# A change to a kernel

A Trainium2 kernel in raw Bass. Each change is traced through the code before it is run; then its result is given, and at the end why.

## The inputs

From the reference program:

~~~python
kernel_name = 'mk_early_fusion_d2_tok_img256_r4_d71518'
~~~

The reference program's inputs, by name, type and shape:

~~~text
x: float32 [16, 3, 128, 128]
txt: float32 [16, 128, 64]
L0_tok_W: float32 [64, 768]
L0_tok_b: float32 [64]
L0_attn_Wq: float32 [512, 64]
L0_attn_Wk: float32 [64, 64]
L0_attn_Wv: float32 [64, 64]
L0_attn_Wo: float32 [64, 512]
L0_ffn_Wg: float32 [64, 8]
L0_ffn_bg: float32 [8]
L0_ffn_W1: float32 [8, 64, 128]
L0_ffn_b1: float32 [8, 128]
L0_ffn_W2: float32 [8, 128, 64]
L0_ffn_b2: float32 [8, 64]
L1_attn_slow_W: float32 [1296, 64]
L1_attn_out_W: float32 [64, 256]
L1_attn_ln_g: float32 [64]
L1_attn_ln_b: float32 [64]
L1_ffn_attention_mask: float32 [8, 1, 1, 1024]
L1_ffn_wr: float32 [64, 1]
L1_ffn_br: float32 [1]
L1_ffn_w1: float32 [64, 256]
L1_ffn_b1: float32 [256]
L1_ffn_w2: float32 [256, 64]
L1_ffn_b2: float32 [64]
~~~

## The kernel

This version passes the check below. Parts that the changes do not touch are left out, as marked.

~~~python
import concourse.bass as bass
from concourse import mybir
from contextlib import ExitStack
F32 = mybir.dt.float32
F32R = mybir.dt.float32r
ALU = mybir.AluOpType
ACT = mybir.ActivationFunctionType
AXL = mybir.AxisListType
IMAGES, CHANNELS, SIDE, PATCH = 16, 3, 128, 16
GRID = SIDE // PATCH
D = 64
SEQ = GRID * GRID + 128
P = 128
TILES = IMAGES * SEQ // P
HEADS = 8
PAIRS = HEADS // 2
EXPERTS, HIDDEN = 8, 128
DH = 32
UNITS = 12
BOTH = 2 * UNITS
ROW = BOTH * DH
FFN_HIDDEN = 256
KEPT = SEQ // 2 - 1
EPS = 1e-5
def token_mixer_kernel(nc, x, txt, tok_W, tok_b, Wq, Wk, Wv, Wo, Wg, bg, W1, b1, W2, b2, slow_W, out_W,
                       ln_g, ln_b, wr, br, w1, fb1, w2, fb2, out):
    ctx = ExitStack()
    with ctx:
        ps = ctx.enter_context(nc.psum_tensor("ps", [P, 8, 512], F32))
        class Place:
            def __init__(self):
                self.stack = ExitStack()
            def __call__(self, name, shape, dtype=F32):
                return self.stack.enter_context(nc.sbuf_tensor(name, shape, dtype))
# ... lines 35 to 38 left out
        ident = sb("ident", [P, P])
        stat = sb("stat", [P, 2, TILES])
        slowT = sb("slowT", [D, HEADS, 162])
        WoutT = sb("WoutT", [P, 2, D])
# ... lines 43 to 105 left out
        fast = Place()
        KK = fast("keys", [P, IMAGES, ROW])[:, :, :]
        UU = fast("values", [P, IMAGES, ROW])[:, :, :]
        prod = fast("prod", [P, IMAGES, ROW])[:, :, :]
        o_tok = prod[:, 0:2, :].rearrange("p a r -> p (a r)").rearrange("p (t d) -> p t d", d=D)
        xT = fast("xT", [D, TILES * P])
        gram = fast("gram", [P, IMAGES, BOTH])
        coef = fast("coef", [P, IMAGES, BOTH])
        QE = fast("QE", [P, UNITS, 2, DH])
        relu_qk = fast("relu_qk", [P, UNITS, 2 * DH])
        exp_qk = fast("exp_qk", [P, UNITS, 2 * DH])
        beta = [fast(f"beta{i}", [P, UNITS, 2]) for i in range(2)]
        top = fast("top", [P, UNITS])
        rk_top = fast("rk_top", [P, UNITS])
        ksum = fast("ksum", [P, BOTH])
        qsum = fast("qsum", [P, BOTH])
        hs = [fast(f"hs{i}", [P, UNITS, DH]) for i in range(2)]
        hsT = fast("hsT", [P, 2, SEQ])
# ... lines 124 to 140 left out
        def sem(name):
            return ctx.enter_context(nc.semaphore(name))
# ... lines 143 to 149 left out
        vec = sem("vec")
# ... lines 151 to 161 left out
        proj_ready, raw_ready, rk_in, rk_exp, pre_used, hs_ready, soft_in, soft_exp, hsT_ready, hsT_evac, mixo_ready, mixo_used = (
            sem(n) for n in ("proj_ready", "raw_ready", "rk_in", "rk_exp", "pre_used", "hs_ready", "soft_in",
                             "soft_exp", "hsT_ready", "hsT_evac", "mixo_ready", "mixo_used"))
        wcol_ready, rank_vec, fup_ready, fgelu_done, fdown_ready, fy_vec, out_ready, stored = (
            sem(n) for n in ("wcol_ready", "rank_vec", "fup_ready", "fgelu_done", "fdown_ready", "fy_vec",
                             "out_ready", "stored"))
        fy_free = sem("fy_free")
        def wait(eng, s, value):
            if not (isinstance(value, int) and value <= 0):
                eng.wait_ge(s, value)
        def in_range(s):
            return not isinstance(s, int) or 0 <= s < IMAGES
        def attention_loop(eng, step):
            for s in range(4):
                step(s, s % 2, s // 2)
            with eng.Fori(2, IMAGES // 2 - 1) as q:
                for e in range(2):
                    step(q * 2 + e, e, q)
            for s in range(IMAGES - 2, IMAGES + 2):
                step(s, s % 2, s // 2)
        class Steps:
            def __init__(self, eng, s):
                self.eng, self.s, self.base, self.n = eng, s, 0, 0
            def then(self, ins):
                ins.then_inc(self.s, 1)
                self.n += 1
                self.eng.wait_ge(self.s, self.base + self.n)
        SLOW_BANKS = (0, 1, 4)
        SCALE = float(D // HEADS) ** -0.5
        def chunk(n):
            return (2 * (n // 3) - n % 3) % 3
        def columns(n, half):
            hd, r = 2 * (n // 3) + half, (n % 3 + half) % 3
            return (8 * r + hd - chunk(n)) // 3
        units = ps[:, 0:6, 0:324].rearrange("p b (s f) -> p b s f", s=2)
        def bs(a):
            return a.rearrange("p (b s) f -> p b s f", s=2)
        def f32(a):
            return a.bitcast(F32)
        block = ctx.enter_context(nc.Block())
        @block.sync
        def _(sp):
# ... lines 204 to 209 left out
            for half in range(2):
                rows_ = slice(D * half, D * half + D)
                sp.dma_start(W1_raw[rows_, :, :], W1.rearrange("e d k -> d e k")).then_inc(ld_moe, 16)
                sp.dma_start(fraw[rows_, FWG:FWG + EXPERTS], Wg).then_inc(ld_moe, 16)
                sp.dma_start(wr_raw[rows_, :], wr).then_inc(ld_moe, 16)
                sp.dma_start(fraw[rows_, FW1:FW1 + FFN_HIDDEN], w1).then_inc(ld_moe, 16)
# ... lines 216 to 223 left out
        def _(pool):
            pool.memset(ident[:, :], 0.0).then_inc(ident_set, 1)
            pool.wait_ge(ident_set, 1)
            pool.affine_select(out=ident[:, :], in_=ident[:, :], compare_op=ALU.not_equal, fill=1.0, base=0,
                               pattern=[[-1, P]], channel_multiplier=1).then_inc(ident_set, 1)
            for c in range(8):
                pool.dma_start(b2rep[8 * c:8 * c + 8, :], b2).then_inc(ld_rep, 16)
            for dst, src in ((bg_sb, bg), (tokb_sb, tok_b), (g_sb, ln_g), (b_sb, ln_b), (br_sb, br), (fb2_sb, fb2)):
                pool.dma_start(dst[:, :], src.partition_broadcast(P)).then_inc(ld_bias, 16)
            pool.wait_ge(ld_rep, 8 * 16)
            pool.tensor_copy(b2blk[:, :, :], b2rep[:, :].unsqueeze(1).to_broadcast([D, 8, D])).then_inc(b2_set, 1)
            pool.wait_ge(b2_set, 1)
            pool.affine_select(out=b2blk[:, :, :], in_=b2blk[:, :, :], compare_op=ALU.is_ge, fill=0.0, base=0,
                               pattern=[[-8, 8], [0, D]], channel_multiplier=1).then_inc(b2_set, 1)
            pool.wait_ge(b2_set, 2)
            pool.affine_select(out=b2blk[:, :, :], in_=b2blk[:, :, :], compare_op=ALU.is_ge, fill=0.0, base=7,
                               pattern=[[8, 8], [0, D]], channel_multiplier=-1).then_inc(b2_set, 1)
            pool.wait_ge(norm_ready, 4)
            masks = Steps(pool, masks_set)
            masks.then(pool.memset(earlier[:, :, :], 1.0))
            for rows_, k, base in ((slice(0, P), 0, 0), (slice(0, D), 1, P), (slice(D, P), 1, 0), (slice(0, P), 2, D)):
# ... lines 245 to 248 left out
        def _(act):
            for half in range(2):
                act.dma_start(Wq_raw[:, :, half, :], Wq.rearrange("(h k) c -> k h c", k=D)).then_inc(ld_attn, 16)
                act.dma_start(Wv_raw[:, half, :], Wv).then_inc(ld_attn, 16)
            act.dma_start(Wk_raw[:, :], Wk).then_inc(ld_attn, 16)
            act.dma_start(Wo_raw[:, :], Wo).then_inc(ld_attn, 16)
# ... lines 255 to 287 left out
            def std(k):
                act.wait_ge(var_ready, k + 1)
                act.activation(stat[:, 1, :], stat[:, 1, :], ACT.Sqrt).then_inc(std_ready, 1)
            def split_xT(k, high):
                for c in range(6):
                    act.wait_ge(tr_ready, 6 * k + c + 1)
                    act.activation(high[:, 512 * c:512 * c + 512], ps[:, c, :], ACT.Copy).then_inc(tr_evac_a, 1)
            std(0)
            split_xT(0, xTH)
            def q_halves(b, e):
                wait(act, score_ready, b * 6 - 6)
                for i in range(PAIRS):
                    act.wait_ge(qp_ready, b * 4 + (i + 1))
                    act.activation(Qs[e][:, 3 * i:3 * i + 3, :, :].rearrange("p r h u -> p h r u"),
                                   ps[:, i % 2, 0:2 * SEQ].rearrange("p (h r u) -> p h r u", h=2, r=3), ACT.Copy)\
                       .then_inc(q_high, 1)
            def exps(b, e):
                wait(act, g_ready, b - 1)
                wait(act, wos_ready, b - 1)
                for m in range(6):
                    act.wait_ge(max_ready, b * 6 + m + 1)
                    for s in range(2):
                        n = 2 * m + s
                        act.activation(probs[e][:, n, :], ps[:, 2 + m % 3, SEQ * s:SEQ * s + SEQ], ACT.Exp,
                                       bias=negmax[e][:, n:n + 1], accum_out=rowsum[e][:, n:n + 1]).then_inc(exp_done, 1)
            def evacuate_g(b, e):
                act.wait_ge(g_ready, b + 1)
                wait(act, mix_ready, b - 1)
                act.activation(Glo[e][:, :, :], ps[:, 6, 0:SEQ], ACT.Copy).then_inc(g_evac, 1)
                act.activation(Ghi[e][:, :, :], ps[0:D, 6, SEQ:2 * SEQ], ACT.Copy).then_inc(g_evac, 1)
            def attention_step(s, e, q):
                if in_range(s + 1):
                    q_halves(s + 1, 1 - e)
                if in_range(s):
                    exps(s, e)
                if in_range(s - 1):
                    evacuate_g(s - 1, 1 - e)
# ... lines 325 to 329 left out
            for c in range(3):
                act.activation(maskT[:, c, :], ps[0:D, 1, P * c:P * c + P], ACT.Copy).then_inc(maskT_evac, 1)
            with act.Fori(0, 6) as ch:
                for e in range(EXPERTS):
                    act.wait_ge(up_ready, ch * 8 + e + 1)
                    act.wait_ge(down_done, ch * 8 + (e - 2 if e >= 4 else 1))
                    act.activation(hid[e % 4], ps[:, e % 2, :], ACT.Gelu, bias=b1T[:, e:e + 1]).then_inc(gelu_done, 1)
            std(2)
            std(3)
            for c in range(0, 6, 2):
                act.wait_ge(tr_ready, 12 + c + 1)
                act.activation(xT[:, 512 * c:512 * c + 512], ps[0:D, c, :], ACT.Copy).then_inc(tr_evac_a, 1)
            def pre(t):
                act.wait_ge(proj_ready, t + 1)
                kt = KK[:, t, :].rearrange("p (u c d) -> p u c d", c=2, d=DH)
                ut = UU[:, t, :].rearrange("p (u f) -> p u f", f=2 * DH)
                act.activation(bs(kt[:, :, 1, :]), units[:, :, :, 64:96], ACT.Copy).then_inc(raw_ready, 1)
                act.activation(bs(ut), units[:, :, :, 96:160], ACT.Copy).then_inc(raw_ready, 1)
                wait(act, pre_used, t)
                act.activation(bs(relu_qk[:, :, :]), units[:, :, :, 0:64], ACT.Relu).then_inc(raw_ready, 1)
                act.activation(bs(exp_qk[:, :, :]), units[:, :, :, 0:64], ACT.Exp).then_inc(raw_ready, 1)
                act.activation(bs(beta[t % 2][:, :, :]), units[:, :, :, 160:162], ACT.Exp, scale=-1.0).then_inc(raw_ready, 1)
            def rk_softmax(t):
                act.wait_ge(rk_in, t + 1)
                kt = KK[:, t, :].rearrange("p (u c d) -> p u c d", c=2, d=DH)[:, :, 1, :]
                act.activation(kt, kt, ACT.Exp).then_inc(rk_exp, 1)
            pre(0)
            rk_softmax(0)
            for t in range(IMAGES):
                if t + 1 < IMAGES:
                    pre(t + 1)
                    act.wait_ge(soft_in, t + 1)
                    act.activation(QE[:, :, 1, :], QE[:, :, 1, :], ACT.Exp).then_inc(soft_exp, 1)
                    rk_softmax(t + 1)
                act.wait_ge(hsT_ready, t + 1)
                wait(act, mixo_ready, t)
                act.activation(hsT[:, :, 0:P], ps[:, 6, 0:2 * P].rearrange("p (c n) -> p c n", c=2), ACT.Copy)\
                   .then_inc(hsT_evac, 1)
                act.activation(hsT[:, :, P:SEQ], ps[:, 6, 2 * P:3 * P].rearrange("p (c n) -> p c n", c=2), ACT.Copy)\
                   .then_inc(hsT_evac, 1)
            std(4)
            split_xT(3, xTH3)
            with act.Fori(0, 3) as c2:
# ... lines 373 to 380 left out
        def _(pe):
            def mm(o, lhsT, rhs, start=True, stop=True):
                return pe.matmul(o, lhsT, rhs, start=start, stop=stop)
            def tr(o, in_):
                k = in_.shape[0]
                return pe.transpose(o, in_, ident[0:k, 0:k])
            def mm_split(o, lhsT, high, low):
                mm(o, lhsT, high, stop=False)
                return mm(o, lhsT, low, start=False)
# ... lines 390 to 428 left out
            def transpose_x(k, src, rows_):
                pe.wait_ge(norm_ready, k + 1)
                for t in range(TILES):
                    last = tr(ps[0:rows_, t // 4, P * (t % 4):P * (t % 4) + P], src[:, t])
                    if t % 4 == 3:
                        last.then_inc(tr_ready, 1)
            transpose_x(0, xn, P)
            pe.wait_ge(tr_evac_v, 6)
            def queries(b, e):
                high, low = (x_[:, bass.ds(b * SEQ, SEQ)].rearrange("c (u r) -> c r u", r=3) for x_ in (xTH, xTL))
                for i in range(PAIRS):
                    wait(pe, qp_evac, b * 4 + (i - 1))
                    mm_split(ps[:, i % 2, 0:SEQ], Nh[:, 2 * i, :], high, low)
                    mm_split(ps[:, i % 2, SEQ:SEQ + P], Nh[:, 2 * i + 1, :], high[:, 1:3, :], low[:, 1:3, :])
                    mm_split(ps[:, i % 2, SEQ + P:2 * SEQ], Nh[:, 2 * i + 1, :], high[:, 0:1, :], low[:, 0:1, :]).then_inc(qp_ready, 1)
            def scores(b, e):
                high, low = (x_[:, bass.ds(b * SEQ, SEQ)].rearrange("c (o j) -> c j o", j=3) for x_ in (xTH, xTL))
                for m in range(6):
                    pe.wait_ge(qp_evac, b * 4 + ((2 * m + 1) // 3 + 1))
                    wait(pe, exp_done, b * 12 + (2 * m - 4))
                    for s in range(2):
                        last = mm_split(ps[:, 2 + m % 3, SEQ * s:SEQ * s + SEQ], Qs[e][:, 2 * m + s, :, :], high, low)
                    last.then_inc(score_ready, 1)
            def values(b):
                wait(pe, v_evac, b * 3)
                mm_split(ps[:, 5, 0:SEQ], WvT[:, :], xTH[:, bass.ds(b * SEQ, SEQ)], xTL[:, bass.ds(b * SEQ, SEQ)]).then_inc(v_ready, 1)
            def mix(b, e):
                pe.wait_ge(g_evac, b * 2 + 2)
                pe.wait_ge(v_evac, b * 3 + 3)
                wait(pe, mix_used, b * 2)
                mm(ps[:, 7, 0:SEQ], Vlo[e][:, :, :], Glo[e][:, :, :], stop=False)
                mm(ps[:, 7, 0:SEQ], Vhi[e][:, :, :], Ghi[e][:, :, :], start=False).then_inc(mix_ready, 1)
# ... lines 461 to 500 left out
            def up(ch, e):
                mm_split(ps[:, e % 2, :], W1s[:, e, :], xTH[:, bass.ds(ch * 512, 512)], xTL[:, bass.ds(ch * 512, 512)])\
                    .then_inc(up_ready, 1)
            def down(ch, e):
                pe.wait_ge(gelu_done, ch * 8 + (e + 1))
                if e == 0:
                    pe.wait_ge(y_used, ch * 4 + 1)
                for s in range(4):
                    last = mm(ps[:, 2 + s, D * e:D * e + D], hid[e % 4][:, P * s:P * s + P], W2_sb[:, e, :])
                last.then_inc(down_done, 1)
            def experts(ch, more):
                for e in range(EXPERTS):
                    down(ch, e)
                    if e + 2 < EXPERTS:
                        up(ch, e + 2)
                    elif more:
                        up(ch + 1, e + 2 - EXPERTS)
# ... lines 518 to 524 left out
            pe.wait_ge(tr_evac_a, 12 + 3)
            pe.wait_ge(tr_evac_v, 12 + 3)
            def project(t):
                wait(pe, raw_ready, 5 * t)
                for b in range(4):
                    mm(ps[:, b, 0:324], xT[:, SEQ * t:SEQ * t + P], slowT[:, 2 * b:2 * b + 2, :])
                for b in range(2):
                    for half in range(2):
                        last = mm(ps[D * half:D * half + D, 4 + b, 0:324], xT[:, SEQ * t + P:SEQ * t + SEQ],
                                  slowT[:, 4 * half + 2 * b:4 * half + 2 * b + 2, :])
                last.then_inc(proj_ready, 1)
            project(0)
            for t in range(IMAGES):
                if t + 1 < IMAGES:
                    project(t + 1)
                pe.wait_ge(hs_ready, t + 1)
                wait(pe, hsT_evac, 2 * t)
                for c in range(3):
                    last = tr(ps[:, 6, P * c:P * c + P], hs[t % 2][:, 4 * c:4 * c + 4, :])
                last.then_inc(hsT_ready, 1)
                pe.wait_ge(hsT_evac, 2 * t + 2)
                wait(pe, mixo_used, 2 * t)
                if t % 2 == 0:
                    parts = ((ps[:, 7, 0:D], 0, P), (ps[0:D, 7, D:2 * D], P, SEQ))
                else:
                    parts = ((ps[D:P, 7, 0:D], 0, D), (ps[:, 7, D:2 * D], D, SEQ))
                for o, c0, c1 in parts:
                    for c in range(2):
                        last = mm(o, hsT[:, c, c0:c1], WoutT[:, c, :], start=(c == 0), stop=(c == 1))
                last.then_inc(mixo_ready, 1)
            transpose_x(3, xn, P)
            pe.wait_ge(tr_evac_v, 15 + 6)
            pe.wait_ge(ld_ffn, 16)
            for c in range(6):
# ... lines 559 to 562 left out
            def fup(ch, e):
                for a in range(2):
                    mm_split(ps[:, 2 * e + a, :], fsplit[:, FW1 + P * a:FW1 + P * a + P], xTH3[:, bass.ds(ch * 512, 512)],
                             xTL3[:, bass.ds(ch * 512, 512)]).then_inc(fup_ready, 1)
            def fdown(ch, e, c2):
                pe.wait_ge(fgelu_done, ch * 2 + 2)
                pe.wait_ge(fy_free, c2 * 2 + 1)
                for s in range(4):
                    for a in range(2):
                        last = mm(ps[:, 4 + e, D * s:D * s + D], fhid[e][:, a, P * s:P * s + P], w2_sb[:, a, :],
                                  start=(a == 0), stop=(a == 1))
                last.then_inc(fdown_ready, 1)
# ... lines 575 to 583 left out
        def _(dve):
# ... lines 585 to 608 left out
            def spread(a):
                return a.unsqueeze(2).to_broadcast([P, TILES, D])
            def layer_norm(k, src, dst, cen, sq):
                st.then(dve.tensor_reduce(stat[:, 0, :], src, axis=AXL.X, op=ALU.add))
                st.then(dve.tensor_scalar(stat[:, 0, :], stat[:, 0, :], 1.0 / D, None, ALU.mult))
                st.then(dve.tensor_tensor(cen, src, spread(stat[:, 0, :]), ALU.subtract))
                st.then(dve.tensor_tensor(sq, cen, cen, ALU.mult))
                st.then(dve.tensor_reduce(stat[:, 1, :], sq, axis=AXL.X, op=ALU.add))
                dve.tensor_scalar(stat[:, 1, :], stat[:, 1, :], 1.0 / D, EPS, ALU.mult, ALU.add).then_inc(var_ready, 1)
                dve.wait_ge(std_ready, k + 1)
                st.then(dve.reciprocal(stat[:, 0, :], stat[:, 1, :]))
                scale = spread(stat[:, 0, :])
                for i in range(2 if len(dst.shape) == 4 else 1):
                    st.then(dve.tensor_tensor(dst[:, :, i, :] if len(dst.shape) == 4 else dst, cen, scale, ALU.mult))
            def split_xT(k, seen, high, low):
                for c in range(6):
                    dve.wait_ge(tr_evac_a, seen + c + 1)
                    dve.tensor_tensor(low[:, 512 * c:512 * c + 512], ps[:, c, :], f32(high[:, 512 * c:512 * c + 512]),
                                      ALU.subtract).then_inc(tr_evac_v, 1)
# ... lines 628 to 630 left out
            def q_halves(b, e):
                for i in range(PAIRS):
                    dve.wait_ge(q_high, b * 4 + (i + 1))
                    to = Qs[e][lo, 3 * i:3 * i + 3, :, :].rearrange("p r h u -> p h r u")
                    dve.tensor_tensor(to, ps[lo, i % 2, 0:2 * SEQ].rearrange("p (h r u) -> p h r u", h=2, r=3), f32(to),
                                      ALU.subtract).then_inc(qp_evac, 1)
            def maxima(b, e):
                wait(dve, exp_done, b * 12 - 12)
                for m in range(6):
                    dve.wait_ge(score_ready, b * 6 + m + 1)
                    dve.tensor_reduce(negmax[e][:, 2 * m:2 * m + 2],
                                      ps[:, 2 + m % 3, 0:2 * SEQ].rearrange("p (h s) -> p h s", h=2), axis=AXL.X,
                                      op=ALU.max, negate=True).then_inc(max_ready, 1)
            def evacuate_v(b, e):
                dve.wait_ge(v_ready, b + 1)
                wait(dve, mix_ready, b - 1)
                for dst, p0, c in ((Vlo[e][0:D, :, :], 0, 0), (Vlo[e][D:P, :, :], D, 1), (Vhi[e][:, :, :], 0, 2)):
                    dve.tensor_copy(dst, ps[p0:p0 + D, 5, D * c:D * c + D].unsqueeze(1).to_broadcast([D, 2, D])).then_inc(v_evac, 1)
            def scale_weights(b, e):
                dve.wait_ge(exp_done, b * 12 + 12)
                wait(dve, wos_ready, b)
                dve.reciprocal(rinv[:, :], rowsum[e][:, :]).then_inc(rinv_set, 1)
                dve.wait_ge(rinv_set, b + 1)
                wait(dve, g_ready, b - 1)
                dve.tensor_tensor(WoS[e][:, :, :], WoT[:, :, :], rinv[:, :].unsqueeze(2).to_broadcast([P, 12, D]), ALU.mult)\
                   .then_inc(wos_ready, 1)
            def residual(b, q, e):
                dve.wait_ge(mix_ready, b + 1)
                own, other = slice(D * e, D * e + D), slice(D - D * e, P - D * e)
                o = ps[:, 7, 0:SEQ].rearrange("p (j d) -> p j d", j=3)
                a = h[own, bass.ds(q * 3 + e, 2), :]
                dve.tensor_tensor(a, a, o[own, 0:3:2, :], ALU.add).then_inc(mix_used, 1)
                a = h[other, bass.ds(q * 3 + 2 * e, 1), :]
                dve.tensor_tensor(a, a, o[other, 1:2, :], ALU.add).then_inc(mix_used, 1)
            def attention_step(s, e, q):
                if in_range(s + 1):
                    q_halves(s + 1, 1 - e)
                if in_range(s):
                    maxima(s, e)
                if in_range(s - 2):
                    residual(s - 2, q - 1, e)
                if in_range(s - 1):
                    scale_weights(s - 1, 1 - e)
                    evacuate_v(s - 1, 1 - e)
# ... lines 675 to 725 left out
            for c in range(1, 6, 2):
                dve.wait_ge(tr_ready, 12 + c + 1)
                dve.tensor_copy(xT[:, 512 * c:512 * c + 512], ps[0:D, c, :]).then_inc(tr_evac_v, 1)
            dve.wait_ge(tr_evac_v, 12 + 3)
            dve.memset(gram[:, :, :], 1.0).then_inc(vec, 1)
            st.n += 1
            st.then(dve.memset(QE[:, :, :, :], 1.0))
            def over_time(a, n):
                return a.unsqueeze(1).to_broadcast([P, n, a.shape[1]])
            def over_width(a):
                return a.unsqueeze(3).to_broadcast([P, a.shape[1], BOTH, DH])
            def pre(t):
                dve.wait_ge(raw_ready, 5 * t + 1)
                kt = KK[:, t, :].rearrange("p (u c d) -> p u c d", c=2, d=DH)
                ut = UU[:, t, :].rearrange("p (r d) -> p r d", d=DH)
                rk, bt = kt[:, :, 1, :], beta[t % 2]
                st.then(dve.tensor_reduce(rk_top[:, :], rk, axis=AXL.X, op=ALU.max))
                dve.tensor_tensor(rk, rk, rk_top[:, :].unsqueeze(2).to_broadcast([P, UNITS, DH]), ALU.subtract).then_inc(rk_in, 1)
                dve.wait_ge(raw_ready, 5 * t + 5)
                st.then(dve.tensor_scalar(bt[:, :, :], bt[:, :, :], 1.0, None, ALU.add))
                st.then(dve.reciprocal(bt[:, :, :], bt[:, :, :]))
                st.then(dve.tensor_tensor(ut, ut, bt[:, :, :].rearrange("p u c -> p (u c)").unsqueeze(2)
                                          .to_broadcast([P, BOTH, DH]), ALU.mult))
                for dst, c in ((QE[:, :, 0, :], 0), (kt[:, :, 0, :], 1)):
                    st.then(dve.scalar_tensor_tensor(out=dst, in0=exp_qk[:, :, DH * c:DH * c + DH], scalar=1.0,
                                                     in1=relu_qk[:, :, DH * c:DH * c + DH], op0=ALU.min, op1=ALU.add))
                dve.sem_inc(pre_used, 1)
            def update(t):
                dve.wait_ge(rk_exp, t + 1)
                kt = KK[:, t, :].rearrange("p (r d) -> p r d", d=DH)
                st.then(dve.tensor_reduce(ksum[:, :], kt, axis=AXL.X, op=ALU.add))
                st.then(dve.reciprocal(ksum[:, :], ksum[:, :]))
                st.then(dve.tensor_tensor(kt, kt, ksum[:, :].unsqueeze(2).to_broadcast([P, BOTH, DH]), ALU.mult))
                if t:
                    pt = prod[:, 0:t, :]
                    st.then(dve.tensor_tensor(pt, KK[:, 0:t, :], over_time(KK[:, t, :], t), ALU.mult))
                    gt = gram[:, 0:t, :]
                    st.then(dve.tensor_reduce(gt, pt.rearrange("p t (r d) -> p t r d", d=DH), axis=AXL.X, op=ALU.add))
                    st.then(dve.scalar_tensor_tensor(out=gt, in0=gt, scalar=-1.0,
                                                     in1=over_time(beta[t % 2][:, :, :].rearrange("p u c -> p (u c)"), t),
                                                     op0=ALU.mult, op1=ALU.mult))
                    pt = prod[:, 0:t + 1, :]
                    st.then(dve.tensor_tensor(pt.rearrange("p t (r d) -> p t r d", d=DH),
                                              UU[:, 0:t + 1, :].rearrange("p t (r d) -> p t r d", d=DH),
                                              over_width(gram[:, 0:t + 1, :]), ALU.mult))
                    st.then(dve.tensor_reduce(UU[:, t, :], pt.rearrange("p t r -> p r t"), axis=AXL.X, op=ALU.add))
            def read(t):
                if t:
                    dve.wait_ge(soft_exp, t)
                qe = QE[:, :, :, :].rearrange("p u c d -> p (u c) d")
                st.then(dve.tensor_reduce(qsum[:, :], qe, axis=AXL.X, op=ALU.add))
                st.then(dve.reciprocal(qsum[:, :], qsum[:, :]))
                pt = prod[:, 0:t + 1, :]
                st.then(dve.tensor_tensor(pt, KK[:, 0:t + 1, :], over_time(QE[:, :, :, :].rearrange("p u c d -> p (u c d)"), t + 1),
                                          ALU.mult))
                ct = coef[:, 0:t + 1, :]
                st.then(dve.tensor_reduce(ct, pt.rearrange("p t (r d) -> p t r d", d=DH), axis=AXL.X, op=ALU.add))
                st.then(dve.tensor_tensor(ct, ct, over_time(qsum[:, :], t + 1), ALU.mult))
                st.then(dve.tensor_tensor(pt.rearrange("p t (r d) -> p t r d", d=DH),
                                          UU[:, 0:t + 1, :].rearrange("p t (r d) -> p t r d", d=DH), over_width(ct), ALU.mult))
                wait(dve, hsT_ready, t - 1)
                dve.tensor_reduce(hs[t % 2][:, :, :], pt.rearrange("p t (u c d) -> p u d t c", c=2, d=DH), axis=AXL.XY,
                                  op=ALU.add).then_inc(hs_ready, 1)
                dve.wait_ge(hs_ready, t + 1)
            def soft(t):
                st.then(dve.tensor_reduce(top[:, :], hs[t % 2][:, :, :], axis=AXL.X, op=ALU.max))
                dve.tensor_tensor(QE[:, :, 1, :], hs[t % 2][:, :, :], top[:, :].unsqueeze(2).to_broadcast([P, UNITS, DH]),
                                  ALU.subtract).then_inc(soft_in, 1)
            def add_out(t):
                dve.wait_ge(mixo_ready, t + 1)
                q, e = t // 2, t % 2
                if e == 0:
                    parts = ((slice(0, P), 3 * q, 0), (slice(0, D), 3 * q + 1, D))
                else:
                    parts = ((slice(D, P), 3 * q + 1, 0), (slice(0, P), 3 * q + 2, D))
                for s, tile, c in parts:
                    dve.tensor_tensor(h[s, tile, :], h[s, tile, :], ps[s, 7, c:c + D], ALU.add).then_inc(mixo_used, 1)
            pre(0)
            update(0)
            for t in range(IMAGES):
                read(t)
                if t + 1 < IMAGES:
                    soft(t)
                    pre(t + 1)
                    update(t + 1)
                add_out(t)
            dve.wait_ge(mixo_used, 2 * IMAGES)
            layer_norm(4, h[:, :, :], xn[:, :, :, :], cen3, sq3)
            dve.sem_inc(norm_ready, 1)
            st.then(dve.tensor_tensor(h[:, :, :], h[:, :, :], x1, ALU.add))
            split_xT(3, 15, xTH3, xTL3)
            for c in range(6):
                dve.wait_ge(wcol_ready, c + 1)
                dve.tensor_scalar(wcols[:, 512 * c:512 * c + 512], ps[:, c, :], br_sb[:, 0:1], None, ALU.add).then_inc(rank_vec, 1)
            dve.wait_ge(rank_vec, 6)
            dve.wait_ge(masks_set, 5)
# ... lines 822 to 851 left out
_INS = ['x', 'txt', 'L0_tok_W', 'L0_tok_b', 'L0_attn_Wq', 'L0_attn_Wk', 'L0_attn_Wv', 'L0_attn_Wo', 'L0_ffn_Wg',
        'L0_ffn_bg', 'L0_ffn_W1', 'L0_ffn_b1', 'L0_ffn_W2', 'L0_ffn_b2', 'L1_attn_slow_W', 'L1_attn_out_W',
        'L1_attn_ln_g', 'L1_attn_ln_b', 'L1_ffn_wr', 'L1_ffn_br', 'L1_ffn_w1', 'L1_ffn_b1', 'L1_ffn_w2', 'L1_ffn_b2']
def kernel(**inputs):
# ... lines 856 to 861 left out
    for name in _INS:
        a = _np.ascontiguousarray(inputs[name])
        arrays[f"in_{name}_dram"] = a
        args.append(nc.dram_tensor(f"in_{name}_dram", a.shape, _mybir.dt.from_np(a.dtype), kind="ExternalInput").ap())
    result = nc.dram_tensor("out_0_dram", (IMAGES, SEQ, D), F32, kind="ExternalOutput").ap()
# ... lines 867 to 870 left out
~~~

## The check

Each version is built for the chip and then run in the instruction-level simulator with its race detector on. The run must end, and the outputs must be finite and agree with the reference within bounds. A version can fail by a data race, a semaphore race, a deadlock, NaN or inf, wrong values, a read of memory that it has not written, or a refusal by the build. The simulator fills memory that was never written with NaN and refuses most reads of bytes that still belong to an earlier tile.

## Change 1, to the kernel above

~~~diff
--- before.py
+++ after.py
@@ -107,10 +107,11 @@
         KK = fast("keys", [P, IMAGES, ROW])[:, :, :]
         UU = fast("values", [P, IMAGES, ROW])[:, :, :]
         prod = fast("prod", [P, IMAGES, ROW])[:, :, :]
+        GRAM_ROWS = [prod[:, 3 * i:3 * i + 3, :] for i in range(2)]
+        SUM_ROWS = [prod[:, 6 + 2 * i:8 + 2 * i, :] for i in range(3)]
+        COEF_ROWS = prod[:, 12:16, :]
         o_tok = prod[:, 0:2, :].rearrange("p a r -> p (a r)").rearrange("p (t d) -> p t d", d=D)
         xT = fast("xT", [D, TILES * P])
-        gram = fast("gram", [P, IMAGES, BOTH])
-        coef = fast("coef", [P, IMAGES, BOTH])
         QE = fast("QE", [P, UNITS, 2, DH])
         relu_qk = fast("relu_qk", [P, UNITS, 2 * DH])
         exp_qk = fast("exp_qk", [P, UNITS, 2 * DH])
@@ -162,6 +163,8 @@
         proj_ready, raw_ready, rk_in, rk_exp, pre_used, hs_ready, soft_in, soft_exp, hsT_ready, hsT_evac, mixo_ready, mixo_used = (
             sem(n) for n in ("proj_ready", "raw_ready", "rk_in", "rk_exp", "pre_used", "hs_ready", "soft_in",
                              "soft_exp", "hsT_ready", "hsT_evac", "mixo_ready", "mixo_used"))
+        keys_ready, gram_prod, gram_used, prod_ready, summed, u_sum, u_evac = (
+            sem(n) for n in ("keys_ready", "gram_prod", "gram_used", "prod_ready", "summed", "u_sum", "u_evac"))
         wcol_ready, rank_vec, fup_ready, fgelu_done, fdown_ready, fy_vec, out_ready, stored = (
             sem(n) for n in ("wcol_ready", "rank_vec", "fup_ready", "fgelu_done", "fdown_ready", "fy_vec",
                              "out_ready", "stored"))
@@ -193,9 +196,23 @@
         def columns(n, half):
             hd, r = 2 * (n // 3) + half, (n % 3 + half) % 3
             return (8 * r + hd - chunk(n)) // 3
-        units = ps[:, 0:6, 0:324].rearrange("p b (s f) -> p b s f", s=2)
-        def bs(a):
-            return a.rearrange("p (b s) f -> p b s f", s=2)
+        FEATURES = 5 * DH + 2
+        units = ps[:, 0:2, 0:3 * FEATURES].rearrange("p b (s f) -> p b s f", s=3)
+        gram = ps[:, 2, 0:IMAGES * BOTH].rearrange("p (t r) -> p t r", r=BOTH)
+        coef = ps[:, 3, 0:IMAGES * BOTH].rearrange("p (t r) -> p t r", r=BOTH)
+        HALF_ROW = ROW // 2
+        U_BANK, HS_BANK, OUT_BANK = 4, 6, 7
+        def bs(a, i):
+            return a[:, 6 * i:6 * i + 6, :].rearrange("p (b s) f -> p b s f", s=3)
+        def sum_chunks(n):
+            return (n + 1) // 2
+        def gram_chunks(n):
+            return (n + 2) // 3
+        def sums_before(t, reading):
+            n = sum(sum_chunks(i) + sum_chunks(i + 1) for i in range(t))
+            return n + sum_chunks(t) if reading else n
+        def grams_before(t):
+            return sum(gram_chunks(i) for i in range(1, t))
         def f32(a):
             return a.bitcast(F32)
         block = ctx.enter_context(nc.Block())
@@ -238,6 +255,13 @@
             pool.wait_ge(b2_set, 2)
             pool.affine_select(out=b2blk[:, :, :], in_=b2blk[:, :, :], compare_op=ALU.is_ge, fill=0.0, base=7,
                                pattern=[[8, 8], [0, D]], channel_multiplier=-1).then_inc(b2_set, 1)
+            for t in range(1, IMAGES):
+                pool.wait_ge(keys_ready, t + 1)
+                for c in range(gram_chunks(t)):
+                    m, n = grams_before(t) + c, min(3, t - 3 * c)
+                    wait(pool, gram_used, m - 1)
+                    pool.tensor_tensor(GRAM_ROWS[m % 2][:, 0:n, :], KK[:, 3 * c:3 * c + n, :],
+                                       KK[:, t, :].unsqueeze(1).to_broadcast([P, n, ROW]), ALU.mult).then_inc(gram_prod, 1)
             pool.wait_ge(norm_ready, 4)
             masks = Steps(pool, masks_set)
             masks.then(pool.memset(earlier[:, :, :], 1.0))
@@ -340,33 +364,48 @@
                 act.wait_ge(tr_ready, 12 + c + 1)
                 act.activation(xT[:, 512 * c:512 * c + 512], ps[0:D, c, :], ACT.Copy).then_inc(tr_evac_a, 1)
             def pre(t):
-                act.wait_ge(proj_ready, t + 1)
-                kt = KK[:, t, :].rearrange("p (u c d) -> p u c d", c=2, d=DH)
+                kt = KK[:, t, :].rearrange("p (u c d) -> p u c d", c=2, d=DH)[:, :, 1, :]
                 ut = UU[:, t, :].rearrange("p (u f) -> p u f", f=2 * DH)
-                act.activation(bs(kt[:, :, 1, :]), units[:, :, :, 64:96], ACT.Copy).then_inc(raw_ready, 1)
-                act.activation(bs(ut), units[:, :, :, 96:160], ACT.Copy).then_inc(raw_ready, 1)
-                wait(act, pre_used, t)
-                act.activation(bs(relu_qk[:, :, :]), units[:, :, :, 0:64], ACT.Relu).then_inc(raw_ready, 1)
-                act.activation(bs(exp_qk[:, :, :]), units[:, :, :, 0:64], ACT.Exp).then_inc(raw_ready, 1)
-                act.activation(bs(beta[t % 2][:, :, :]), units[:, :, :, 160:162], ACT.Exp, scale=-1.0).then_inc(raw_ready, 1)
+                for i in range(2):
+                    act.wait_ge(proj_ready, 2 * t + i + 1)
+                    act.activation(bs(kt, i), units[:, :, :, 64:96], ACT.Copy).then_inc(raw_ready, 1)
+                    act.activation(bs(ut, i), units[:, :, :, 96:160], ACT.Copy).then_inc(raw_ready, 1)
+                    wait(act, pre_used, t)
+                    act.activation(bs(relu_qk[:, :, :], i), units[:, :, :, 0:64], ACT.Relu).then_inc(raw_ready, 1)
+                    act.activation(bs(exp_qk[:, :, :], i), units[:, :, :, 0:64], ACT.Exp).then_inc(raw_ready, 1)
+                    act.activation(bs(beta[t % 2][:, :, :], i), units[:, :, :, 160:162], ACT.Exp, scale=-1.0).then_inc(raw_ready, 1)
             def rk_softmax(t):
                 act.wait_ge(rk_in, t + 1)
                 kt = KK[:, t, :].rearrange("p (u c d) -> p u c d", c=2, d=DH)[:, :, 1, :]
                 act.activation(kt, kt, ACT.Exp).then_inc(rk_exp, 1)
+            def transposed_state(t):
+                act.wait_ge(hsT_ready, t + 1)
+                wait(act, mixo_ready, t)
+                act.activation(hsT[:, :, 0:P], ps[:, OUT_BANK, 0:2 * P].rearrange("p (c n) -> p c n", c=2), ACT.Copy)\
+                   .then_inc(hsT_evac, 1)
+                act.activation(hsT[:, :, P:SEQ], ps[:, OUT_BANK, 2 * P:3 * P].rearrange("p (c n) -> p c n", c=2), ACT.Copy)\
+                   .then_inc(hsT_evac, 1)
             pre(0)
             rk_softmax(0)
+            pre(1)
             for t in range(IMAGES):
+                if t:
+                    act.wait_ge(soft_in, t)
+                    act.activation(QE[:, :, 1, :], QE[:, :, 1, :], ACT.Exp).then_inc(soft_exp, 1)
                 if t + 1 < IMAGES:
-                    pre(t + 1)
-                    act.wait_ge(soft_in, t + 1)
-                    act.activation(QE[:, :, 1, :], QE[:, :, 1, :], ACT.Exp).then_inc(soft_exp, 1)
                     rk_softmax(t + 1)
-                act.wait_ge(hsT_ready, t + 1)
-                wait(act, mixo_ready, t)
-                act.activation(hsT[:, :, 0:P], ps[:, 6, 0:2 * P].rearrange("p (c n) -> p c n", c=2), ACT.Copy)\
-                   .then_inc(hsT_evac, 1)
-                act.activation(hsT[:, :, P:SEQ], ps[:, 6, 2 * P:3 * P].rearrange("p (c n) -> p c n", c=2), ACT.Copy)\
-                   .then_inc(hsT_evac, 1)
+                if t:
+                    act.wait_ge(u_sum, t)
+                    act.activation(UU[:, t, :].rearrange("p (b r) -> p b r", b=2), ps[:, U_BANK:U_BANK + 2, 0:HALF_ROW],
+                                   ACT.Copy).then_inc(u_evac, 1)
+                    transposed_state(t - 1)
+                if t + 2 < IMAGES:
+                    pre(t + 2)
+                act.wait_ge(summed, sums_before(t + 1, False))
+                wait(act, hsT_ready, t - 1)
+                act.activation(hs[t % 2][:, :, :], ps[:, HS_BANK, 0:HALF_ROW].rearrange("p (u d) -> p u d", d=DH), ACT.Copy)\
+                   .then_inc(hs_ready, 1)
+            transposed_state(IMAGES - 1)
             std(4)
             split_xT(3, xTH3)
             with act.Fori(0, 3) as c2:
@@ -525,33 +564,71 @@
             pe.wait_ge(tr_evac_a, 12 + 3)
             pe.wait_ge(tr_evac_v, 12 + 3)
             def project(t):
-                wait(pe, raw_ready, 5 * t)
-                for b in range(4):
-                    mm(ps[:, b, 0:324], xT[:, SEQ * t:SEQ * t + P], slowT[:, 2 * b:2 * b + 2, :])
+                wait(pe, raw_ready, 10 * t)
+                here, there = xT[:, SEQ * t:SEQ * t + P], xT[:, SEQ * t + P:SEQ * t + SEQ]
                 for b in range(2):
-                    for half in range(2):
-                        last = mm(ps[D * half:D * half + D, 4 + b, 0:324], xT[:, SEQ * t + P:SEQ * t + SEQ],
-                                  slowT[:, 4 * half + 2 * b:4 * half + 2 * b + 2, :])
+                    last = mm(ps[:, b, 0:3 * FEATURES], here, slowT[:, 3 * b:3 * b + 3, :])
                 last.then_inc(proj_ready, 1)
-            project(0)
-            for t in range(IMAGES):
-                if t + 1 < IMAGES:
-                    project(t + 1)
+                pe.wait_ge(raw_ready, 10 * t + 5)
+                mm(ps[:, 0, 0:2 * FEATURES], here, slowT[:, 6:8, :])
+                for half in range(2):
+                    rows_, hd = slice(D * half, D * half + D), 4 * half
+                    mm(ps[rows_, 0, 2 * FEATURES:3 * FEATURES], there, slowT[:, hd, :])
+                    last = mm(ps[rows_, 1, 0:3 * FEATURES], there, slowT[:, hd + 1:hd + 4, :])
+                last.then_inc(proj_ready, 1)
+            def sum_update(t):
+                wait(pe, u_evac, t - 1)
+                for c in range(sum_chunks(t)):
+                    m = sums_before(t, False) + c
+                    pe.wait_ge(prod_ready, m + 1)
+                    for i in range(min(2, t - 2 * c)):
+                        for half in range(2):
+                            last = mm(ps[:, U_BANK + half, 0:HALF_ROW], ident[:, :],
+                                      SUM_ROWS[m % 3][:, i, HALF_ROW * half:HALF_ROW * half + HALF_ROW],
+                                      start=(c == 0 and i == 0), stop=False)
+                    last.then_inc(summed, 1)
+                for half in range(2):
+                    last = mm(ps[:, U_BANK + half, 0:HALF_ROW], ident[:, :],
+                              UU[:, t, HALF_ROW * half:HALF_ROW * half + HALF_ROW], start=False)
+                last.then_inc(u_sum, 1)
+            def sum_reading(t):
+                wait(pe, hs_ready, t)
+                for c in range(sum_chunks(t + 1)):
+                    m = sums_before(t, True) + c
+                    pe.wait_ge(prod_ready, m + 1)
+                    n = min(2, t + 1 - 2 * c)
+                    for i in range(n):
+                        row = SUM_ROWS[m % 3][:, i, :].rearrange("p (u c d) -> p c u d", c=2, d=DH)
+                        for memory in range(2):
+                            last = mm(ps[:, HS_BANK, 0:HALF_ROW], ident[:, :], row[:, memory, :, :],
+                                      start=(c == 0 and i == 0 and memory == 0), stop=(2 * c + i == t and memory == 1))
+                    last.then_inc(summed, 1)
+            def output_rows(t):
                 pe.wait_ge(hs_ready, t + 1)
-                wait(pe, hsT_evac, 2 * t)
+                wait(pe, mixo_used, 2 * t)
                 for c in range(3):
-                    last = tr(ps[:, 6, P * c:P * c + P], hs[t % 2][:, 4 * c:4 * c + 4, :])
+                    last = tr(ps[:, OUT_BANK, P * c:P * c + P], hs[t % 2][:, 4 * c:4 * c + 4, :])
                 last.then_inc(hsT_ready, 1)
                 pe.wait_ge(hsT_evac, 2 * t + 2)
-                wait(pe, mixo_used, 2 * t)
+                o = ps[:, OUT_BANK, 3 * P:4 * P]
                 if t % 2 == 0:
-                    parts = ((ps[:, 7, 0:D], 0, P), (ps[0:D, 7, D:2 * D], P, SEQ))
+                    parts = ((o[:, 0:D], 0, P), (o[0:D, D:2 * D], P, SEQ))
                 else:
-                    parts = ((ps[D:P, 7, 0:D], 0, D), (ps[:, 7, D:2 * D], D, SEQ))
-                for o, c0, c1 in parts:
+                    parts = ((o[D:P, 0:D], 0, D), (o[:, D:2 * D], D, SEQ))
+                for o_, c0, c1 in parts:
                     for c in range(2):
-                        last = mm(o, hsT[:, c, c0:c1], WoutT[:, c, :], start=(c == 0), stop=(c == 1))
+                        last = mm(o_, hsT[:, c, c0:c1], WoutT[:, c, :], start=(c == 0), stop=(c == 1))
                 last.then_inc(mixo_ready, 1)
+            project(0)
+            project(1)
+            for t in range(IMAGES):
+                if t:
+                    sum_update(t)
+                    output_rows(t - 1)
+                if t + 2 < IMAGES:
+                    project(t + 2)
+                sum_reading(t)
+            output_rows(IMAGES - 1)
             transpose_x(3, xn, P)
             pe.wait_ge(tr_evac_v, 15 + 6)
             pe.wait_ge(ld_ffn, 16)
@@ -727,67 +804,60 @@
                 dve.wait_ge(tr_ready, 12 + c + 1)
                 dve.tensor_copy(xT[:, 512 * c:512 * c + 512], ps[0:D, c, :]).then_inc(tr_evac_v, 1)
             dve.wait_ge(tr_evac_v, 12 + 3)
-            dve.memset(gram[:, :, :], 1.0).then_inc(vec, 1)
-            st.n += 1
             st.then(dve.memset(QE[:, :, :, :], 1.0))
             def over_time(a, n):
                 return a.unsqueeze(1).to_broadcast([P, n, a.shape[1]])
             def over_width(a):
                 return a.unsqueeze(3).to_broadcast([P, a.shape[1], BOTH, DH])
-            def pre(t):
-                dve.wait_ge(raw_ready, 5 * t + 1)
+            def keys_in(t):
+                dve.wait_ge(raw_ready, 10 * t + 6)
                 kt = KK[:, t, :].rearrange("p (u c d) -> p u c d", c=2, d=DH)
                 ut = UU[:, t, :].rearrange("p (r d) -> p r d", d=DH)
                 rk, bt = kt[:, :, 1, :], beta[t % 2]
                 st.then(dve.tensor_reduce(rk_top[:, :], rk, axis=AXL.X, op=ALU.max))
                 dve.tensor_tensor(rk, rk, rk_top[:, :].unsqueeze(2).to_broadcast([P, UNITS, DH]), ALU.subtract).then_inc(rk_in, 1)
-                dve.wait_ge(raw_ready, 5 * t + 5)
+                dve.wait_ge(raw_ready, 10 * t + 10)
                 st.then(dve.tensor_scalar(bt[:, :, :], bt[:, :, :], 1.0, None, ALU.add))
                 st.then(dve.reciprocal(bt[:, :, :], bt[:, :, :]))
                 st.then(dve.tensor_tensor(ut, ut, bt[:, :, :].rearrange("p u c -> p (u c)").unsqueeze(2)
                                           .to_broadcast([P, BOTH, DH]), ALU.mult))
-                for dst, c in ((QE[:, :, 0, :], 0), (kt[:, :, 0, :], 1)):
-                    st.then(dve.scalar_tensor_tensor(out=dst, in0=exp_qk[:, :, DH * c:DH * c + DH], scalar=1.0,
-                                                     in1=relu_qk[:, :, DH * c:DH * c + DH], op0=ALU.min, op1=ALU.add))
+                st.then(dve.scalar_tensor_tensor(out=kt[:, :, 0, :], in0=exp_qk[:, :, DH:2 * DH], scalar=1.0,
+                                                 in1=relu_qk[:, :, DH:2 * DH], op0=ALU.min, op1=ALU.add))
+            def query(t):
+                st.then(dve.scalar_tensor_tensor(out=QE[:, :, 0, :], in0=exp_qk[:, :, 0:DH], scalar=1.0,
+                                                 in1=relu_qk[:, :, 0:DH], op0=ALU.min, op1=ALU.add))
                 dve.sem_inc(pre_used, 1)
-            def update(t):
+            def keys(t):
                 dve.wait_ge(rk_exp, t + 1)
                 kt = KK[:, t, :].rearrange("p (r d) -> p r d", d=DH)
                 st.then(dve.tensor_reduce(ksum[:, :], kt, axis=AXL.X, op=ALU.add))
                 st.then(dve.reciprocal(ksum[:, :], ksum[:, :]))
-                st.then(dve.tensor_tensor(kt, kt, ksum[:, :].unsqueeze(2).to_broadcast([P, BOTH, DH]), ALU.mult))
-                if t:
-                    pt = prod[:, 0:t, :]
-                    st.then(dve.tensor_tensor(pt, KK[:, 0:t, :], over_time(KK[:, t, :], t), ALU.mult))
-                    gt = gram[:, 0:t, :]
-                    st.then(dve.tensor_reduce(gt, pt.rearrange("p t (r d) -> p t r d", d=DH), axis=AXL.X, op=ALU.add))
-                    st.then(dve.scalar_tensor_tensor(out=gt, in0=gt, scalar=-1.0,
-                                                     in1=over_time(beta[t % 2][:, :, :].rearrange("p u c -> p (u c)"), t),
-                                                     op0=ALU.mult, op1=ALU.mult))
-                    pt = prod[:, 0:t + 1, :]
-                    st.then(dve.tensor_tensor(pt.rearrange("p t (r d) -> p t r d", d=DH),
-                                              UU[:, 0:t + 1, :].rearrange("p t (r d) -> p t r d", d=DH),
-                                              over_width(gram[:, 0:t + 1, :]), ALU.mult))
-                    st.then(dve.tensor_reduce(UU[:, t, :], pt.rearrange("p t r -> p r t"), axis=AXL.X, op=ALU.add))
-            def read(t):
-                if t:
-                    dve.wait_ge(soft_exp, t)
-                qe = QE[:, :, :, :].rearrange("p u c d -> p (u c) d")
-                st.then(dve.tensor_reduce(qsum[:, :], qe, axis=AXL.X, op=ALU.add))
-                st.then(dve.reciprocal(qsum[:, :], qsum[:, :]))
-                pt = prod[:, 0:t + 1, :]
-                st.then(dve.tensor_tensor(pt, KK[:, 0:t + 1, :], over_time(QE[:, :, :, :].rearrange("p u c d -> p (u c d)"), t + 1),
-                                          ALU.mult))
-                ct = coef[:, 0:t + 1, :]
-                st.then(dve.tensor_reduce(ct, pt.rearrange("p t (r d) -> p t r d", d=DH), axis=AXL.X, op=ALU.add))
-                st.then(dve.tensor_tensor(ct, ct, over_time(qsum[:, :], t + 1), ALU.mult))
-                st.then(dve.tensor_tensor(pt.rearrange("p t (r d) -> p t r d", d=DH),
-                                          UU[:, 0:t + 1, :].rearrange("p t (r d) -> p t r d", d=DH), over_width(ct), ALU.mult))
-                wait(dve, hsT_ready, t - 1)
-                dve.tensor_reduce(hs[t % 2][:, :, :], pt.rearrange("p t (u c d) -> p u d t c", c=2, d=DH), axis=AXL.XY,
-                                  op=ALU.add).then_inc(hs_ready, 1)
+                dve.tensor_tensor(kt, kt, ksum[:, :].unsqueeze(2).to_broadcast([P, BOTH, DH]), ALU.mult).then_inc(keys_ready, 1)
+                dve.wait_ge(keys_ready, t + 1)
+            def by_width(a):
+                return a.rearrange("p t (r d) -> p t r d", d=DH)
+            def gram_sums(t, c):
+                m, n = grams_before(t) + c, min(3, t - 3 * c)
+                dve.wait_ge(gram_prod, m + 1)
+                dve.tensor_reduce(gram[:, 3 * c:3 * c + n, :], by_width(GRAM_ROWS[m % 2][:, 0:n, :]), axis=AXL.X, op=ALU.add)\
+                   .then_inc(gram_used, 1)
+            def scale_gram(t):
+                dve.wait_ge(gram_used, grams_before(t + 1))
+                gt = gram[:, 0:t, :]
+                st.then(dve.scalar_tensor_tensor(out=gt, in0=gt, scalar=-1.0,
+                                                 in1=over_time(beta[t % 2][:, :, :].rearrange("p u c -> p (u c)"), t),
+                                                 op0=ALU.mult, op1=ALU.mult))
+            def weigh_values(m, first, n, weights):
+                wait(dve, summed, m - 2)
+                dve.tensor_tensor(by_width(SUM_ROWS[m % 3][:, 0:n, :]), by_width(UU[:, first:first + n, :]),
+                                  over_width(weights[:, first:first + n, :]), ALU.mult).then_inc(prod_ready, 1)
+            def coef_sums(t, c):
+                n = min(4, t + 1 - 4 * c)
+                st.then(dve.tensor_tensor(COEF_ROWS[:, 0:n, :], KK[:, 4 * c:4 * c + n, :],
+                                          over_time(QE[:, :, :, :].rearrange("p u c d -> p (u c d)"), n), ALU.mult))
+                st.then(dve.tensor_reduce(coef[:, 4 * c:4 * c + n, :], by_width(COEF_ROWS[:, 0:n, :]), axis=AXL.X, op=ALU.add))
+            def soft(t):
                 dve.wait_ge(hs_ready, t + 1)
-            def soft(t):
                 st.then(dve.tensor_reduce(top[:, :], hs[t % 2][:, :, :], axis=AXL.X, op=ALU.max))
                 dve.tensor_tensor(QE[:, :, 1, :], hs[t % 2][:, :, :], top[:, :].unsqueeze(2).to_broadcast([P, UNITS, DH]),
                                   ALU.subtract).then_inc(soft_in, 1)
@@ -799,16 +869,49 @@
                 else:
                     parts = ((slice(D, P), 3 * q + 1, 0), (slice(0, P), 3 * q + 2, D))
                 for s, tile, c in parts:
-                    dve.tensor_tensor(h[s, tile, :], h[s, tile, :], ps[s, 7, c:c + D], ALU.add).then_inc(mixo_used, 1)
-            pre(0)
-            update(0)
+                    dve.tensor_tensor(h[s, tile, :], h[s, tile, :], ps[s, OUT_BANK, 3 * P + c:3 * P + c + D], ALU.add)\
+                       .then_inc(mixo_used, 1)
+            keys_in(0)
+            query(0)
+            keys(0)
             for t in range(IMAGES):
-                read(t)
-                if t + 1 < IMAGES:
-                    soft(t)
-                    pre(t + 1)
-                    update(t + 1)
-                add_out(t)
+                more = t + 1 < IMAGES
+                if t:
+                    soft(t - 1)
+                    for c in range(sum_chunks(t)):
+                        weigh_values(sums_before(t, False) + c, 2 * c, min(2, t - 2 * c), gram)
+                if t:
+                    dve.wait_ge(soft_exp, t)
+                st.then(dve.tensor_reduce(qsum[:, :], QE[:, :, :, :].rearrange("p u c d -> p (u c) d"), axis=AXL.X, op=ALU.add))
+                st.then(dve.reciprocal(qsum[:, :], qsum[:, :]))
+                if more:
+                    keys_in(t + 1)
+                done = 0
+                for c in range((t + 4) // 4):
+                    coef_sums(t, c)
+                    if c == 0 and more:
+                        keys(t + 1)
+                    elif more and done < gram_chunks(t + 1):
+                        gram_sums(t + 1, done)
+                        done += 1
+                if more:
+                    query(t + 1)
+                ct = coef[:, 0:t + 1, :]
+                st.then(dve.tensor_tensor(ct, ct, over_time(qsum[:, :], t + 1), ALU.mult))
+                for c in range(sum_chunks(t + 1)):
+                    if 2 * c + 2 > t:
+                        wait(dve, u_evac, t)
+                    weigh_values(sums_before(t, True) + c, 2 * c, min(2, t + 1 - 2 * c), coef)
+                    if more and c % 2 == 0 and done < gram_chunks(t + 1):
+                        gram_sums(t + 1, done)
+                        done += 1
+                if more:
+                    for c in range(done, gram_chunks(t + 1)):
+                        gram_sums(t + 1, c)
+                    scale_gram(t + 1)
+                if t:
+                    add_out(t - 1)
+            add_out(IMAGES - 1)
             dve.wait_ge(mixo_used, 2 * IMAGES)
             layer_norm(4, h[:, :, :], xn[:, :, :, :], cen3, sq3)
             dve.sem_inc(norm_ready, 1)
~~~

### Trace

1. Hunks in order.
 - SBUF: `gram` and `coef` leave SBUF. `prod` is divided into `GRAM_ROWS` (rows 0-5), `SUM_ROWS` (6-11) and `COEF_ROWS` (12-15).
 - Seven semaphores are added.
 - PSUM: `units` shrinks to banks 0-1, `gram` is bank 2, `coef` bank 3, U banks 4-5, HS bank 6, OUT bank 7. Index helpers are added.
 - Pool gains the key products.
 - ACT: `pre` runs in two halves, and UU and hs are evacuated from PSUM.
 - PE: `project` runs in two halves; `sum_update`, `sum_reading` and `output_rows` are added.
 - DVE: the gram memset goes; `pre/update/read` split into `keys_in`, `query`, `keys`, `gram_sums`, `scale_gram`, `weigh_values`, `coef_sums`. `add_out` reads bank 7 from column 384.

2. Sizes. A bank holds 512 fp32. `3 * FEATURES` = 486, `IMAGES * BOTH` = 384, `HALF_ROW` = 384, and bank 7 holds 384 + 128 = 512. GRAM uses 2x3 rows, SUM 3x2, COEF 4, which is 16 = IMAGES. SBUF use falls.

3. Does the new projection keep the unit order? The old units 0-7 were `here` heads 0-7, and units 8-11 were `there` heads `4*half + 0..3`. The new first half gives heads 0-5 in banks 0-1. The second gives heads 6, 7 in bank 0, then head `4*half` in bank 0 slot 2 and `4*half+1..+3` in bank 1. `bs(a, 1)` maps these to units 6-11, so the order is the same. All these matmuls are single ones with start, so a `first_mm` clear breaks no sum.

4. Are banks 0-1 handed over safely? ACT makes ten `raw_ready` increments per t. `project(t)` waits 10t, and its second half waits 10t+5. ACT waits `proj_ready` 2t+1 and 2t+2. DVE waits 10t+6 for both key halves and 10t+10 for everything else. For t=1 these are 10, 15, 3/4, 16, 20, which is consistent.

5. Could `pre(t+2)`, now earlier, overwrite live scratch? It waits `pre_used` >= t+2, incremented after `query(t+1)` in DVE trip t. `exp_qk` and `relu_qk` for t+1 are then read. `beta[t%2]` was last read by `scale_gram(t)` at the end of trip t-1, before `query(t+1)`. `st.then` waits close both. KK and UU rows t+2 are fresh.

6. Pool products. `keys_ready` >= t+1 covers row t and all lower rows. Product m reuses slot m%2 and waits `gram_used` >= m-1, so product m-2 has been reduced. `grams_before(1)`=0, (2)=1, (3)=2, (4)=3, (5)=5: chunk counts 1,1,1,2. DVE reduces in the same m order. The operands are SBUF only, as the Trainium skill's GPSIMD page demands; each core reads only its own partitions and no product of its own.

7. Is every gram chunk reduced before scaling? Trip t takes some in the coef loop, some in the value loop, and the rest in `range(done, gram_chunks(t + 1))`. `scale_gram(t+1)` waits `gram_used` >= `grams_before(t + 2)`, the exact total. In the coef loop `keys(t+1)` comes at c=0, before any `gram_sums`, so Pool can proceed. The new gram writes follow update t's reads on DVE's FIFO, with `st` completions between.

8. Operand rules. `scale_gram` has in0 and out in PSUM and beta in SBUF. `weigh_values` has UU in SBUF and weights in PSUM. The ct scaling has one PSUM input. Each respects one PSUM tensor input and 4-byte writes. Banks 2 and 3 are touched by DVE alone once the loop starts; ACT's earlier evacuation of bank 2 precedes `pre(0)`, and the first DVE writes there follow `raw_ready`.

9. Sum chunk numbering. Trip 0 has reading m=0. Trip 1 has update m=1, reading m=2. Trip 2 has update m=3, reading m=4,5. `sums_before(2, False)` = (0+1)+(1+1) = 3, which agrees. Slot m%3 is rewritten after `summed` >= m-2, meaning chunk m-3 was consumed. PE waits `prod_ready` m+1. Trip 15's update has 8 chunks and its reading 8.

10. Update arithmetic. The old code put gram[t]=1 so that UU[t] itself entered. The new one adds `UU[:, t, ...]` through `ident` with start=False in the same bank. Each half bank gets its own start at c=0, i=0. There is one open group per bank, so no bits are lost. PE's read of UU[t] follows DVE's beta scaling, waited before `prod_ready`. ACT overwrites UU[t] only after `u_sum` >= t.

11. Can DVE read UU[t] too early? In reading t the wait on `u_evac` t occurs when 2c+2 > t. At t=4 that is c=2 (row 4); at t=5, c=2 (rows 4,5); at t=15, c=7. The chunk holding row t is always guarded, and trip t+1's updates inherit the order. U banks are rewritten after `u_evac` >= t-1.

12. Reading arithmetic. `row[:, memory]` is [P,12,32] = 384 columns. Both memories and all rows accumulate in bank 6 with one start. ACT waits `summed` >= `sums_before(t + 1, False)`, which includes reading t. PE reuses bank 6 after `hs_ready` >= t.

13. hs slots. ACT rewrites `hs[t%2]` after `hsT_ready` >= t-1, so `output_rows(t-2)` is transposed. The DVE reader `soft(t-2)` precedes `soft(t-1)`, whose `soft_in` t ACT already waited. QE's second half goes soft, exp, `soft_exp` t, read; its first half is rewritten by `query(t+1)` after all coef sums.

14. Bank 7. `output_rows(t)` waits `mixo_used` 2t before transposing, then `hsT_evac` 2t+2 before its matmuls. DVE reads after `mixo_ready`. Transposes and matmuls are therefore never concurrent with ACT or DVE there. ACT's `mixo_ready` t guards hsT.

15. Is there a cycle? Startup: `project(1)` needs 15 from `pre(1)`, which needs `query(0)`; that is free once `pre(0)` completes. Trip 0: `project(2)` needs `raw_ready` 25, which needs `query(1)`, which needs `keys(1)`, satisfied by `rk_softmax(1)` issued before `pre(2)`. DVE reaches `query` before any wait on `summed` of reading. Trip 7: DVE's update chunks need PE in `sum_update(7)`, which PE reaches after `sum_reading(6)`. ACT then has soft exp, `rk_softmax(8)`, `u_sum`, `hsT_ready`, `pre(9)`, matching PE's `sum_update`, `output_rows(6)`, `project(9)`, `sum_reading(7)`. `output_rows(6)` needs `mixo_used` 12 from `add_out(5)`, ending DVE trip 6. Tail: `output_rows(15)` needs 30, given by `add_out(14)`, and `add_out(15)` needs `mixo_ready` 16. No cycle appears.

16. The removed memset carried `.then_inc(vec, 1)` and `st.n += 1` together, so the count stays matched. How Steps is set up for DVE is left out. After the loop, `mixo_used` 32 implies PE, ACT and Pool are finished with these buffers. Aliases in the left-out allocation lines cannot be checked; `fast` tensors after xT move lower by 3072 bytes, and their first writes follow `tr_ready` 18 and `std_ready` 4, when PE and ACT are out of the earlier phases.

17. Weighing: every count agrees. The riskiest new access is ACT's write of UU[t] from banks 4-5 between PE's read and DVE's read. `act.wait_ge(u_sum, t)` and `wait(dve, u_evac, t)` close it. The forecast is a pass, with remaining doubt in unseen aliases and same-engine PSUM reuse.

Verdict before the run: it passes the check (chance of passing: 84 in 100).

### Result

The version passed the check.

## Why change 1 passed

A near version read memory that it had not written, or went out of bounds:

~~~text
RuntimeError: Attempt to read data for sbuf tensor hs0 (id: 92) accessed memory that's uninitialized
~~~

From that version to this one:

~~~diff
--- before.py
+++ after.py
@@ -858,4 +858,5 @@
                 st.then(dve.tensor_reduce(coef[:, 4 * c:4 * c + n, :], by_width(COEF_ROWS[:, 0:n, :]), axis=AXL.X, op=ALU.add))
             def soft(t):
+                dve.wait_ge(hs_ready, t + 1)
                 st.then(dve.tensor_reduce(top[:, :], hs[t % 2][:, :, :], axis=AXL.X, op=ALU.max))
                 dve.tensor_tensor(QE[:, :, 1, :], hs[t % 2][:, :, :], top[:, :].unsqueeze(2).to_broadcast([P, UNITS, DH]),
~~~

The place that could most easily have broken is the read of `hs` in `soft(t)`. Before the change DVE itself wrote `hs[t % 2]` by `tensor_reduce`, and `read(t)` ended with `dve.wait_ge(hs_ready, t + 1)`. Now DVE only forms products, PE adds them in bank 6, and ACT copies the sum to `hs[t % 2]` and increments `hs_ready`. DVE's queue order does not order that write before the read.

In trip 1 DVE calls `soft(0)` first. Its last wait on `summed` in trip 0 is for m=0, `wait(dve, summed, -2)`, which issues nothing. The gram waits concern Pool's products and DVE's own reductions, and the waits on ACT (`raw_ready` 20, `rk_exp` 2) are met by instructions that ACT issues before its copy to `hs0`. Only `dve.wait_ge(hs_ready, t + 1)`, here value 1, proves that ACT's copy has landed.

The near version lacks exactly this line and stopped on uninitialized `hs0`; the reader is likely the `tensor_reduce` in `soft(0)`, though the message names only the tensor. In later trips an absent wait could let old slot data through; not run.

The rule comes from the code and the Trainium skill's architecture page: engines run in parallel and are ordered only by semaphores. The other handovers hold too, such as `wait(dve, u_evac, t)` before the chunk with row t.

The trace in hindsight. The forecast was right. Steps 9 to 13 decided it, with the chunk numbers, the `u_evac` guard and the slot reuse; recounted, trip 2 does use m=3 for the update and 4, 5 for the reading. Of `hs`, step 13 treated only the rewriting, and it never quoted `dve.wait_ge(hs_ready, t + 1)` in `soft`, the line whose absence stopped the near version. Step 17 named the UU handover as riskiest instead. Step 16 rested on left-out lines for the DVE `Steps` setup and for aliases; the pass settles both doubts in the simulator, and settles nothing about the chip.

To carry over. When a buffer's producer moves from the consumer's own engine to another one, check that the first consumer waits on the new producer's completion semaphore, as well as checking that the slot is free to rewrite.
